# A change to a kernel

A Trainium2 kernel in raw Bass. Each change is traced through the code before it is run; then its result is given, and at the end why.

## The inputs

The reference program's inputs, by name, type and shape:

~~~text
x: float32 [32, 32, 512]
condB_coeff: float32 [32]
itok_B_0_15: int32 [32]
mask_Bx4096x4096_ik1: int32 [32, 512, 512]
L0_cond_W: float32 [512, 512]
L0_cond_b: float32 [512]
L1_cond_weights: float32 [16, 32, 32]
~~~

## The kernel

This version passes the check below.

~~~python
from contextlib import ExitStack
import concourse.bass as bass
from concourse import mybir
F32 = mybir.dt.float32
I32 = mybir.dt.int32
ALU = mybir.AluOpType
ACT = mybir.ActivationFunctionType
AX_X = mybir.AxisListType.X
P = 128
def cond_resid_kernel(
    nc: bass.Bass,
    x: bass.AP,
    coeff: bass.AP,
    cond: bass.AP,
    mask: bass.AP,
    W: bass.AP,
    bias: bass.AP,
    weights: bass.AP,
    out: bass.AP,
):
    B, S, D = x.shape
    NCOND, C, _ = weights.shape
    T = D // P
    BG = P // S
    G = B // BG
    SLOTS = 2 * BG
    LAST = G - 1
    GAP = P // NCOND
    assert S == C == 32 and T == BG == 4 and G % 2 == 0 and B * S == 2 * T * P and 2 * NCOND == C
    x_v = x.rearrange("b s d -> (b s) d").rearrange("(n p r) d -> n p (r d)", n=2, r=T)
    out_v = out.rearrange("(g b) s d -> g (b s) d", b=BG)
    mask_v = mask.rearrange("b (p t) o -> b p (t o)", p=P)
    w_v = W.rearrange("(p q) i -> p q i", q=T)
    cw_v = weights.rearrange("n c d -> n (c d)")
    with ExitStack() as ctx:
        def sb(name, shape, dt=F32):
            return ctx.enter_context(nc.sbuf_tensor(name, shape, dt))
        def pb(name, shape):
            return ctx.enter_context(nc.psum_tensor(name, shape, F32))
        def sem(name):
            return ctx.enter_context(nc.semaphore(name))
        raw = sb("raw", [P, SLOTS, T * D], I32)
        sgn = sb("sgn", [P, SLOTS, T * D])
        x_in = sgn[:, SLOTS - 2:SLOTS, :]
        ones_w = sgn[:, 0, :]
        xT = sb("xT", [P, T, B * S])
        x1 = sb("x1", [P, SLOTS, D])
        w_in = x1[:, 0:T, :]
        cw = x1[:, T:T + C * C // D, :].rearrange("n a e -> n (a e)")
        y = sb("y", [P, G, D])
        wT = sb("wT", [P, T, D])
        w2 = sb("w2", [P, B, C])
        x_now = sb("x_now", [P, 2, T, P])
        w2_now = sb("w2_now", [P, 2, BG * C])
        ident = sb("ident", [P, P])
        kq = sb("kq", [P, 1])
        ones = sb("ones", [C, P])
        row = sb("row", [1, 2 * B])
        cond_row = sb("cond_row", [1, B], I32)
        wrap = sb("wrap", [1, 2 * B])
        bias_row = sb("bias_row", [1, D])
        bias_all = sb("bias_all", [P, D])
        twice_c = sb("twice_c", [P, B])
        minus_c = sb("minus_c", [P, B])
        onehot = sb("onehot", [P, T, B])
        acc = pb("acc", [P, BG, D])
        mix = pb("mix", [P, 2, D])
        gat = pb("gat", [P, 2, D])
        mask_landed = [sem(f"mask_landed{n}") for n in range(SLOTS)]
        half_landed = [sem(f"half_landed{n}") for n in range(2)]
        w_landed = sem("w_landed")
        x_landed = [sem(f"x_landed{n}") for n in range(2)]
        small_landed = sem("small_landed")
        cw_zero = sem("cw_zero")
        cw_landed = sem("cw_landed")
        cw_ready = sem("cw_ready")
        ident_zero = sem("ident_zero")
        ident_ready = sem("ident_ready")
        ones_w_zero = sem("ones_w_zero")
        ones_w_ready = sem("ones_w_ready")
        table_step = sem("table_step")
        row_ready = sem("row_ready")
        bc_done = sem("bc_done")
        bias_done = sem("bias_done")
        bias_ready = sem("bias_ready")
        coeff_ready = sem("coeff_ready")
        onehot_ready = sem("onehot_ready")
        gather_done = sem("gather_done")
        w2_turned = sem("w2_turned")
        wT_done = sem("wT_done")
        wT_ready = sem("wT_ready")
        xtr_done = sem("xtr_done")
        xT_act = sem("xT_act")
        xT_dve = sem("xT_dve")
        staged = sem("staged")
        signs = sem("signs")
        acc_done = sem("acc_done")
        x1_ready = sem("x1_ready")
        mix_done = sem("mix_done")
        y_ready = sem("y_ready")
        stored = sem("stored")
        last_stored = sem("last_stored")
        block = ctx.enter_context(nc.Block())
        @block.sync
        def _(sp):
            sp.dma_start(w_in, w_v).then_inc(w_landed, 16)
            for n in range(2):
                sp.dma_start(x_in[:, n, :], x_v[n, :, :]).then_inc(x_landed[n], 16)
            for b in range(B - 1):
                if b >= SLOTS:
                    sp.wait_ge(acc_done, b - SLOTS + 1)
                sp.dma_start(raw[:, b % SLOTS, :], mask_v[b, :, :]).then_inc(mask_landed[b % SLOTS], 16)
            sp.wait_ge(acc_done, B - SLOTS)
            for n in range(2):
                lo = 2 * D * n
                sp.dma_start(raw[:, SLOTS - 1, lo:lo + 2 * D], mask_v[B - 1, :, lo:lo + 2 * D])\
                    .then_inc(half_landed[n], 16)
            for g in range(LAST):
                sp.wait_ge(y_ready, g + 1)
                sp.dma_start(out_v[g, :, :], y[:, g, :]).then_inc(stored, 16)
            sp.wait_ge(y_ready, G)
            sp.dma_start(out_v[LAST, 0:P - S, :], y[0:P - S, LAST, :]).then_inc(last_stored, 16)
            sp.wait_ge(y_ready, G + 1)
            sp.dma_start(out_v[LAST, P - S:P, :], y[P - S:P, LAST, :]).then_inc(last_stored, 16)
            sp.wait_ge(last_stored, 32)
            sp.wait_ge(stored, 16 * LAST)
        @block.gpsimd
        def _(pool):
            nc.gpsimd.iota(kq[:, :], [[0, 1]], base=0, channel_multiplier=1,
                           allow_small_or_imprecise_dtypes=True)
            nc.gpsimd.memset(ones[:, :], 1.0)
            nc.gpsimd.memset(ident[:, :], 0.0).then_inc(ident_zero, 1)
            pool.wait_ge(ident_zero, 1)
            nc.gpsimd.affine_select(out=ident[:, :], in_=ident[:, :], compare_op=ALU.not_equal, fill=1.0,
                                    base=0, pattern=[[-1, P]], channel_multiplier=1).then_inc(ident_ready, 1)
            nc.gpsimd.memset(ones_w, 0.0).then_inc(ones_w_zero, 1)
            pool.wait_ge(ones_w_zero, 1)
            ones_tp = ones_w.rearrange("p (t o) -> p t o", t=T)
            nc.gpsimd.affine_select(out=ones_tp, in_=ones_tp, compare_op=ALU.not_equal, fill=1.0,
                                    base=0, pattern=[[1, T], [-1, D]], channel_multiplier=T)\
                .then_inc(ones_w_ready, 1)
            pool.wait_ge(cw_landed, 16)
            nc.gpsimd.tensor_scalar(cw[:, 0:C * C:C + 1], cw[:, 0:C * C:C + 1], 1.0, None, ALU.add)\
                .then_inc(cw_ready, 1)
            for g in range(G):
                if g == 0:
                    pool.wait_ge(xT_act, 2)
                elif g == G // 2:
                    pool.wait_ge(xT_act, 3)
                    pool.wait_ge(xT_dve, 1)
                if g >= 2:
                    pool.wait_ge(mix_done, 2 * g - 2)
                nc.gpsimd.tensor_copy(x_now[:, g % 2, :, :], xT[:, :, P * g:P * g + P]).then_inc(staged, BG // 2)
                if g == 0:
                    pool.wait_ge(w2_turned, 2)
                if g >= 2:
                    pool.wait_ge(y_ready, g - 1)
                nc.gpsimd.tensor_copy(w2_now[:, g % 2, :].rearrange("p (b d) -> p b d", b=BG),
                                      w2[:, BG * g:BG * g + BG, :]).then_inc(staged, BG // 2)
        @block.scalar
        def _(act):
            act.dma_start(cond_row[:, :], cond.unsqueeze(0)).then_inc(small_landed, 16)
            act.dma_start(row[:, B:2 * B], coeff.unsqueeze(0)).then_inc(small_landed, 16)
            act.dma_start(bias_row[:, :], bias.unsqueeze(0)).then_inc(small_landed, 16)
            act.wait_ge(cw_zero, 1)
            act.dma_start(cw[0:P:GAP, :], cw_v).then_inc(cw_landed, 16)
            def copy_x(n, t, banks):
                act.wait_ge(xtr_done, T * n + t + 2)
                nc.scalar.activation(xT[:, t:t + 2, D * n:D * n + D], banks, ACT.Copy).then_inc(xT_act, 1)
            copy_x(0, 0, mix[:, :, :])
            copy_x(0, 2, gat[:, :, :])
            copy_x(1, 0, acc[:, 0:2, :])
            act.wait_ge(bias_done, 1)
            nc.scalar.activation(bias_all[:, :], gat[:, 0, :], ACT.Copy).then_inc(bias_ready, 1)
            def evacuate(b):
                act.wait_ge(acc_done, b + 1)
                return nc.scalar.activation(x1[:, b % SLOTS, :], acc[:, b % BG, :], ACT.Copy)
            def convert_slice(b, t):
                lo = D * t
                return nc.scalar.activation(sgn[:, b % SLOTS, lo:lo + D], raw[:, b % SLOTS, lo:lo + D], ACT.Identity,
                                            bias=minus_c[:, b:b + 1], scale=twice_c[:, b:b + 1])
            for b in range(B - 4):
                evacuate(b).then_inc(x1_ready, 1)
            evacuate(B - 4)
            act.wait_ge(mask_landed[SLOTS - 2], 16 * (B // SLOTS))
            convert_slice(B - 2, T - 1).then_inc(x1_ready, 1)
            evacuate(B - 3)
            act.wait_ge(half_landed[0], 16)
            convert_slice(B - 1, 1).then_inc(x1_ready, 1)
            evacuate(B - 2).then_inc(x1_ready, 1)
            evacuate(B - 1).then_inc(x1_ready, 1)
        @block.vector
        def _(dve):
            nc.vector.memset(cw, 0.0).then_inc(cw_zero, 1)
            dve.wait_ge(small_landed, 48)
            nc.vector.tensor_scalar(wrap[:, 0:B], cond_row[:, :], 0.0, float(NCOND), ALU.is_lt, ALU.mult)\
                .then_inc(table_step, 1)
            dve.wait_ge(table_step, 1)
            nc.vector.tensor_tensor(wrap[:, B:2 * B], cond_row[:, :], wrap[:, 0:B], ALU.add)\
                .then_inc(table_step, 1)
            dve.wait_ge(table_step, 2)
            nc.vector.tensor_scalar(row[:, 0:B], wrap[:, B:2 * B], 0.0, float(NCOND - 1), ALU.max, ALU.min)\
                .then_inc(row_ready, 1)
            dve.wait_ge(bc_done, 1)
            nc.vector.tensor_scalar(onehot[:, :, :], gat[:, 1, 0:B].unsqueeze(1).to_broadcast([P, T, B]),
                                    float(GAP), kq[:, 0:1], ALU.mult, ALU.is_equal).then_inc(onehot_ready, 1)
            nc.vector.tensor_scalar(twice_c[:, :], gat[:, 1, B:2 * B], 2.0, None, ALU.mult).then_inc(coeff_ready, 1)
            nc.vector.tensor_scalar(minus_c[:, :], gat[:, 1, B:2 * B], -1.0, None, ALU.mult).then_inc(coeff_ready, 1)
            dve.wait_ge(ones_w_ready, 1)
            for t in range(0, T, 2):
                dve.wait_ge(wT_done, t + 2)
                nc.vector.tensor_tensor(wT[:, t:t + 2, :], acc[:, t:t + 2, :],
                                        ones_w.rearrange("p (t o) -> p t o", t=T)[:, t:t + 2, :], ALU.add)\
                    .then_inc(wT_ready, 1)
            dve.wait_ge(xtr_done, 2 * T)
            nc.vector.tensor_copy(xT[:, 2:T, D:2 * D], acc[:, 2:T, :]).then_inc(xT_dve, 1)
            for n in range(2):
                dve.wait_ge(gather_done, 1)
                nc.vector.transpose(
                    w2[:, :, n * NCOND:n * NCOND + NCOND].rearrange("p b d -> p d b"),
                    mix[:, n, :].rearrange("p (d c) -> p d c", c=C)).then_inc(w2_turned, 1)
            def convert(b, t0, t1):
                lo, hi = D * t0, D * t1
                return nc.vector.tensor_scalar(sgn[:, b % SLOTS, lo:hi], raw[:, b % SLOTS, lo:hi],
                                               twice_c[:, b:b + 1], minus_c[:, b:b + 1], ALU.mult, ALU.add)
            def finish(g, p0, p1):
                nc.vector.scalar_tensor_tensor(y[p0:p1, g, :], bias_all[p0:p1, :], gat[p0:p1, g % 2, 0:1],
                                               mix[p0:p1, g % 2, :], ALU.mult, ALU.add).then_inc(y_ready, 1)
            dve.wait_ge(coeff_ready, 2)
            for b in range(B - 1):
                dve.wait_ge(mask_landed[b % SLOTS], 16 * (b // SLOTS) + 16)
                convert(b, 0, T if b < B - 2 else T - 1).then_inc(signs, 1)
                if b == BG:
                    dve.wait_ge(bias_ready, 1)
                if b % BG == 0 and b > 0:
                    dve.wait_ge(mix_done, 2 * (b // BG))
                    finish(b // BG - 1, 0, P)
            dve.wait_ge(half_landed[0], 16)
            convert(B - 1, 0, 1)
            dve.wait_ge(half_landed[1], 16)
            convert(B - 1, 2, T).then_inc(signs, 1)
            dve.wait_ge(mix_done, 2 * G - 1)
            finish(LAST, 0, P - S)
            dve.wait_ge(mix_done, 2 * G)
            finish(LAST, P - S, P)
        @block.tensor
        def _(pe):
            pe.wait_ge(ident_ready, 1)
            pe.wait_ge(w_landed, 16)
            for t in range(T):
                for q in range(T):
                    last = nc.tensor.transpose(acc[:, t, :].rearrange("p (a q) -> p q a", q=T)[:, q, :],
                                               w_in[:, q, :].rearrange("p (a t) -> p t a", t=T)[:, t, :],
                                               ident[:, :])
                last.then_inc(wT_done, 1)
            pe.wait_ge(row_ready, 1)
            nc.tensor.matmul(gat[:, 1, 0:2 * B], ones[0:1, :], row[:, :], start=True, stop=True).then_inc(bc_done, 1)
            def transpose_x(n, t, bank):
                for r in range(T):
                    last = nc.tensor.transpose(bank.rearrange("p (i r) -> p r i", r=T)[:, r, :],
                                               x_in[:, n, D * r:D * r + D].rearrange("p (a t) -> p t a", t=T)[:, t, :],
                                               ident[:, :])
                last.then_inc(xtr_done, 1)
            pe.wait_ge(x_landed[0], 16)
            transpose_x(0, 0, mix[:, 0, :])
            transpose_x(0, 1, mix[:, 1, :])
            transpose_x(0, 2, gat[:, 0, :])
            pe.wait_ge(onehot_ready, 1)
            pe.wait_ge(coeff_ready, 2)
            transpose_x(0, 3, gat[:, 1, :])
            pe.wait_ge(x_landed[1], 16)
            pe.wait_ge(wT_ready, 2)
            for t in range(T):
                transpose_x(1, t, acc[:, t, :])
            pe.wait_ge(xT_act, 2)
            nc.tensor.matmul(gat[:, 0, :], ones[0:1, :], bias_row[:, :], start=True, stop=True).then_inc(bias_done, 1)
            pe.wait_ge(cw_ready, 1)
            for n in range(2):
                last = nc.tensor.matmul(
                    mix[:, n, :], onehot[:, :, :].rearrange("n t b -> n (t b)"),
                    cw.rearrange("n (c d) -> n d c", c=C)[:, n * NCOND:n * NCOND + NCOND, :],
                    start=True, stop=True)
            last.then_inc(gather_done, 1)
            def linear(g, j):
                for t in range(T):
                    nc.tensor.matmul(acc[S * t:S * t + S, j, :], x_now[:, g, t, S * j:S * j + S], wT[:, t, :],
                                     start=True, stop=False)
            def signed(g, j):
                for t in range(T):
                    last = nc.tensor.matmul(acc[S * t:S * t + S, j, :], x_now[:, g, t, S * j:S * j + S],
                                            sgn[:, BG * g + j, D * t:D * t + D], start=False, stop=True)
                last.then_inc(acc_done, 1)
            def second(g, j):
                return nc.tensor.matmul(mix[S * j:S * j + S, g, :], w2_now[:, g, C * j:C * j + C],
                                        x1[:, BG * g + j, :], start=True, stop=True)
            pe.wait_ge(xT_act, 3)
            pe.wait_ge(xT_dve, 1)
            pe.wait_ge(bias_ready, 1)
            with nc.Fori(0, B, SLOTS, engines=bass.OrderedEngineSet([pe.engine]), hint_back_edge=True) as turn:
                for g in range(2):
                    first = BG * g
                    pe.wait_ge(staged, turn + (first + BG // 2))
                    for j in range(BG):
                        linear(g, j)
                        if j >= 2:
                            pe.wait_ge(x1_ready, turn + (first + j - 1))
                        pe.wait_ge(signs, turn + (first + j + 1))
                        signed(g, j)
                    pe.wait_ge(staged, turn + (first + BG))
                    nc.tensor.matmul(gat[:, g, 0:1], w2_now[0:C, g, :], ones[0:C, 0:1], start=True, stop=True)
                    pe.wait_ge(x1_ready, turn + (first + BG - 1))
                    for j in range(BG - 1):
                        last = second(g, j)
                    last.then_inc(mix_done, 1)
                    pe.wait_ge(x1_ready, turn + (first + BG))
                    second(g, BG - 1).then_inc(mix_done, 1)
_INS = ["x", "condB_coeff", "itok_B_0_15", "mask_Bx4096x4096_ik1", "L0_cond_W", "L0_cond_b", "L1_cond_weights"]
def kernel(**inputs):
    import numpy as _np
    import concourse.bacc as _bacc
    from concourse import mybir as _mybir
    from concourse.bass_utils import run_bass_kernel_spmd as _run
    nc = _bacc.Bacc("TRN2", target_bir_lowering=False, num_devices=1)
    arrays, args = {}, []
    for name in _INS:
        a = _np.ascontiguousarray(inputs[name])
        arrays[f"in_{name}_dram"] = a
        args.append(nc.dram_tensor(f"in_{name}_dram", a.shape, _mybir.dt.from_np(a.dtype), kind="ExternalInput").ap())
    out = nc.dram_tensor("out_dram", inputs["x"].shape, _mybir.dt.float32, kind="ExternalOutput").ap()
    cond_resid_kernel(nc, *args, out)
    r = _run(nc, [arrays], core_ids=[0])
    return r.results[0]["out_dram"]
~~~

## The check

Each version is built for the chip and then run in the instruction-level simulator with its race detector on. The run must end, and the outputs must be finite and agree with the reference within bounds. A version can fail by a data race, a semaphore race, a deadlock, NaN or inf, wrong values, a read of memory that it has not written, or a refusal by the build. The simulator fills memory that was never written with NaN and refuses most reads of bytes that still belong to an earlier tile. The race detector takes semaphore waits and drains, with what follows from them, as order. Queue order serves between TensorE's matmuls and transposes, except in the row-tile case below; on another engine it does not order a compute instruction's write after an earlier compute instruction's read, whatever the distance. It also counts as data races, when nothing orders them, two engines on one PSUM bank and 32-partition quadrant, reads included; two matmuls from different row tiles of one tiling mode into one bank and quadrant; and two Pool instructions in which different Q7 cores both read or both write the same 16 partitions, the cores being counted from each operand's start partition. A wait on an engine's compute instruction covers its earlier compute instructions. Most reads of SBUF or PSUM bytes last written under another tensor's name are refused, padding included.

## Change 1, to the kernel above

~~~diff
--- before.py
+++ after.py
@@ -25,6 +25,7 @@
     G = B // BG
     SLOTS = 2 * BG
     LAST = G - 1
+    HALF = D // 2
     GAP = P // NCOND
     assert S == C == 32 and T == BG == 4 and G % 2 == 0 and B * S == 2 * T * P and 2 * NCOND == C
     x_v = x.rearrange("b s d -> (b s) d").rearrange("(n p r) d -> n p (r d)", n=2, r=T)
@@ -91,7 +92,6 @@
         wT_ready = sem("wT_ready")
         xtr_done = sem("xtr_done")
         xT_act = sem("xT_act")
-        xT_dve = sem("xT_dve")
         staged = sem("staged")
         signs = sem("signs")
         acc_done = sem("acc_done")
@@ -119,10 +119,13 @@
                 sp.wait_ge(y_ready, g + 1)
                 sp.dma_start(out_v[g, :, :], y[:, g, :]).then_inc(stored, 16)
             sp.wait_ge(y_ready, G)
-            sp.dma_start(out_v[LAST, 0:P - S, :], y[0:P - S, LAST, :]).then_inc(last_stored, 16)
-            sp.wait_ge(y_ready, G + 1)
-            sp.dma_start(out_v[LAST, P - S:P, :], y[P - S:P, LAST, :]).then_inc(last_stored, 16)
-            sp.wait_ge(last_stored, 32)
+            sp.dma_start(out_v[LAST, 0:P // 2, :], y[0:P // 2, LAST, :]).then_inc(last_stored, 16)
+            for n in range(2):
+                lo = HALF * n
+                sp.wait_ge(y_ready, G + 1 + n)
+                sp.dma_start(out_v[LAST, P // 2:P, lo:lo + HALF], y[P // 2:P, LAST, lo:lo + HALF])\
+                    .then_inc(last_stored, 16)
+            sp.wait_ge(last_stored, 48)
             sp.wait_ge(stored, 16 * LAST)
         @block.gpsimd
         def _(pool):
@@ -133,6 +136,15 @@
             pool.wait_ge(ident_zero, 1)
             nc.gpsimd.affine_select(out=ident[:, :], in_=ident[:, :], compare_op=ALU.not_equal, fill=1.0,
                                     base=0, pattern=[[-1, P]], channel_multiplier=1).then_inc(ident_ready, 1)
+            pool.wait_ge(small_landed, 48)
+            nc.gpsimd.tensor_scalar(wrap[:, 0:B], cond_row[:, :], 0.0, float(NCOND), ALU.is_lt, ALU.mult)\
+                .then_inc(table_step, 1)
+            pool.wait_ge(table_step, 1)
+            nc.gpsimd.tensor_tensor(wrap[:, B:2 * B], cond_row[:, :], wrap[:, 0:B], ALU.add)\
+                .then_inc(table_step, 1)
+            pool.wait_ge(table_step, 2)
+            nc.gpsimd.tensor_scalar(row[:, 0:B], wrap[:, B:2 * B], 0.0, float(NCOND - 1), ALU.max, ALU.min)\
+                .then_inc(row_ready, 1)
             nc.gpsimd.memset(ones_w, 0.0).then_inc(ones_w_zero, 1)
             pool.wait_ge(ones_w_zero, 1)
             ones_tp = ones_w.rearrange("p (t o) -> p t o", t=T)
@@ -146,15 +158,12 @@
                 if g == 0:
                     pool.wait_ge(xT_act, 2)
                 elif g == G // 2:
-                    pool.wait_ge(xT_act, 3)
-                    pool.wait_ge(xT_dve, 1)
+                    pool.wait_ge(xT_act, 4)
                 if g >= 2:
-                    pool.wait_ge(mix_done, 2 * g - 2)
+                    pool.wait_ge(y_ready, g - 1)
                 nc.gpsimd.tensor_copy(x_now[:, g % 2, :, :], xT[:, :, P * g:P * g + P]).then_inc(staged, BG // 2)
                 if g == 0:
                     pool.wait_ge(w2_turned, 2)
-                if g >= 2:
-                    pool.wait_ge(y_ready, g - 1)
                 nc.gpsimd.tensor_copy(w2_now[:, g % 2, :].rearrange("p (b d) -> p b d", b=BG),
                                       w2[:, BG * g:BG * g + BG, :]).then_inc(staged, BG // 2)
         @block.scalar
@@ -170,37 +179,21 @@
             copy_x(0, 0, mix[:, :, :])
             copy_x(0, 2, gat[:, :, :])
             copy_x(1, 0, acc[:, 0:2, :])
+            copy_x(1, 2, acc[:, 2:T, :])
             act.wait_ge(bias_done, 1)
             nc.scalar.activation(bias_all[:, :], gat[:, 0, :], ACT.Copy).then_inc(bias_ready, 1)
-            def evacuate(b):
+            def evacuate(b, lo, hi):
                 act.wait_ge(acc_done, b + 1)
-                return nc.scalar.activation(x1[:, b % SLOTS, :], acc[:, b % BG, :], ACT.Copy)
-            def convert_slice(b, t):
-                lo = D * t
-                return nc.scalar.activation(sgn[:, b % SLOTS, lo:lo + D], raw[:, b % SLOTS, lo:lo + D], ACT.Identity,
-                                            bias=minus_c[:, b:b + 1], scale=twice_c[:, b:b + 1])
-            for b in range(B - 4):
-                evacuate(b).then_inc(x1_ready, 1)
-            evacuate(B - 4)
-            act.wait_ge(mask_landed[SLOTS - 2], 16 * (B // SLOTS))
-            convert_slice(B - 2, T - 1).then_inc(x1_ready, 1)
-            evacuate(B - 3)
-            act.wait_ge(half_landed[0], 16)
-            convert_slice(B - 1, 1).then_inc(x1_ready, 1)
-            evacuate(B - 2).then_inc(x1_ready, 1)
-            evacuate(B - 1).then_inc(x1_ready, 1)
+                return nc.scalar.activation(x1[:, b % SLOTS, lo:hi], acc[:, b % BG, lo:hi], ACT.Copy)
+            for b in range(0, B, BG):
+                evacuate(b, 0, D)
+                evacuate(b + 1, 0, D).then_inc(x1_ready, 1)
+                evacuate(b + 2, 0, D).then_inc(x1_ready, 1)
+                evacuate(b + 3, 0, HALF).then_inc(x1_ready, 1)
+                evacuate(b + 3, HALF, D).then_inc(x1_ready, 1)
         @block.vector
         def _(dve):
             nc.vector.memset(cw, 0.0).then_inc(cw_zero, 1)
-            dve.wait_ge(small_landed, 48)
-            nc.vector.tensor_scalar(wrap[:, 0:B], cond_row[:, :], 0.0, float(NCOND), ALU.is_lt, ALU.mult)\
-                .then_inc(table_step, 1)
-            dve.wait_ge(table_step, 1)
-            nc.vector.tensor_tensor(wrap[:, B:2 * B], cond_row[:, :], wrap[:, 0:B], ALU.add)\
-                .then_inc(table_step, 1)
-            dve.wait_ge(table_step, 2)
-            nc.vector.tensor_scalar(row[:, 0:B], wrap[:, B:2 * B], 0.0, float(NCOND - 1), ALU.max, ALU.min)\
-                .then_inc(row_ready, 1)
             dve.wait_ge(bc_done, 1)
             nc.vector.tensor_scalar(onehot[:, :, :], gat[:, 1, 0:B].unsqueeze(1).to_broadcast([P, T, B]),
                                     float(GAP), kq[:, 0:1], ALU.mult, ALU.is_equal).then_inc(onehot_ready, 1)
@@ -212,8 +205,6 @@
                 nc.vector.tensor_tensor(wT[:, t:t + 2, :], acc[:, t:t + 2, :],
                                         ones_w.rearrange("p (t o) -> p t o", t=T)[:, t:t + 2, :], ALU.add)\
                     .then_inc(wT_ready, 1)
-            dve.wait_ge(xtr_done, 2 * T)
-            nc.vector.tensor_copy(xT[:, 2:T, D:2 * D], acc[:, 2:T, :]).then_inc(xT_dve, 1)
             for n in range(2):
                 dve.wait_ge(gather_done, 1)
                 nc.vector.transpose(
@@ -223,26 +214,26 @@
                 lo, hi = D * t0, D * t1
                 return nc.vector.tensor_scalar(sgn[:, b % SLOTS, lo:hi], raw[:, b % SLOTS, lo:hi],
                                                twice_c[:, b:b + 1], minus_c[:, b:b + 1], ALU.mult, ALU.add)
-            def finish(g, p0, p1):
-                nc.vector.scalar_tensor_tensor(y[p0:p1, g, :], bias_all[p0:p1, :], gat[p0:p1, g % 2, 0:1],
-                                               mix[p0:p1, g % 2, :], ALU.mult, ALU.add).then_inc(y_ready, 1)
+            def finish(g, p0, p1, lo, hi):
+                nc.vector.scalar_tensor_tensor(y[p0:p1, g, lo:hi], bias_all[p0:p1, lo:hi], gat[p0:p1, g % 2, 0:1],
+                                               mix[p0:p1, g % 2, lo:hi], ALU.mult, ALU.add).then_inc(y_ready, 1)
             dve.wait_ge(coeff_ready, 2)
             for b in range(B - 1):
                 dve.wait_ge(mask_landed[b % SLOTS], 16 * (b // SLOTS) + 16)
-                convert(b, 0, T if b < B - 2 else T - 1).then_inc(signs, 1)
-                if b == BG:
-                    dve.wait_ge(bias_ready, 1)
+                convert(b, 0, T).then_inc(signs, 1)
                 if b % BG == 0 and b > 0:
-                    dve.wait_ge(mix_done, 2 * (b // BG))
-                    finish(b // BG - 1, 0, P)
+                    dve.wait_ge(mix_done, 3 * (b // BG))
+                    finish(b // BG - 1, 0, P, 0, D)
             dve.wait_ge(half_landed[0], 16)
-            convert(B - 1, 0, 1)
+            convert(B - 1, 0, 2)
             dve.wait_ge(half_landed[1], 16)
             convert(B - 1, 2, T).then_inc(signs, 1)
-            dve.wait_ge(mix_done, 2 * G - 1)
-            finish(LAST, 0, P - S)
-            dve.wait_ge(mix_done, 2 * G)
-            finish(LAST, P - S, P)
+            dve.wait_ge(mix_done, 3 * G - 2)
+            finish(LAST, 0, P // 2, 0, D)
+            dve.wait_ge(mix_done, 3 * G - 1)
+            finish(LAST, P // 2, P, 0, HALF)
+            dve.wait_ge(mix_done, 3 * G)
+            finish(LAST, P // 2, P, HALF, D)
         @block.tensor
         def _(pe):
             pe.wait_ge(ident_ready, 1)
@@ -290,30 +281,36 @@
                     last = nc.tensor.matmul(acc[S * t:S * t + S, j, :], x_now[:, g, t, S * j:S * j + S],
                                             sgn[:, BG * g + j, D * t:D * t + D], start=False, stop=True)
                 last.then_inc(acc_done, 1)
-            def second(g, j):
-                return nc.tensor.matmul(mix[S * j:S * j + S, g, :], w2_now[:, g, C * j:C * j + C],
-                                        x1[:, BG * g + j, :], start=True, stop=True)
-            pe.wait_ge(xT_act, 3)
-            pe.wait_ge(xT_dve, 1)
+            def second(g, j, lo, hi):
+                return nc.tensor.matmul(mix[S * j:S * j + S, g, lo:hi], w2_now[:, g, C * j:C * j + C],
+                                        x1[:, BG * g + j, lo:hi], start=True, stop=True)
+            pe.wait_ge(xT_act, 4)
             pe.wait_ge(bias_ready, 1)
             with nc.Fori(0, B, SLOTS, engines=bass.OrderedEngineSet([pe.engine]), hint_back_edge=True) as turn:
                 for g in range(2):
                     first = BG * g
                     pe.wait_ge(staged, turn + (first + BG // 2))
-                    for j in range(BG):
+                    for j in range(2):
                         linear(g, j)
-                        if j >= 2:
-                            pe.wait_ge(x1_ready, turn + (first + j - 1))
                         pe.wait_ge(signs, turn + (first + j + 1))
                         signed(g, j)
+                    linear(g, 2)
+                    linear(g, 3)
+                    pe.wait_ge(signs, turn + (first + 3))
+                    signed(g, 2)
                     pe.wait_ge(staged, turn + (first + BG))
                     nc.tensor.matmul(gat[:, g, 0:1], w2_now[0:C, g, :], ones[0:C, 0:1], start=True, stop=True)
-                    pe.wait_ge(x1_ready, turn + (first + BG - 1))
-                    for j in range(BG - 1):
-                        last = second(g, j)
-                    last.then_inc(mix_done, 1)
-                    pe.wait_ge(x1_ready, turn + (first + BG))
-                    second(g, BG - 1).then_inc(mix_done, 1)
+                    pe.wait_ge(x1_ready, turn + (first + 1))
+                    second(g, 0, 0, D)
+                    second(g, 1, 0, D).then_inc(mix_done, 1)
+                    pe.wait_ge(signs, turn + (first + 4))
+                    signed(g, 3)
+                    pe.wait_ge(x1_ready, turn + (first + 2))
+                    second(g, 2, 0, D)
+                    pe.wait_ge(x1_ready, turn + (first + 3))
+                    second(g, 3, 0, HALF).then_inc(mix_done, 1)
+                    pe.wait_ge(x1_ready, turn + (first + 4))
+                    second(g, 3, HALF, D).then_inc(mix_done, 1)
 _INS = ["x", "condB_coeff", "itok_B_0_15", "mask_Bx4096x4096_ik1", "L0_cond_W", "L0_cond_b", "L1_cond_weights"]
 def kernel(**inputs):
     import numpy as _np
~~~

### Trace

1. Hunks in order; asserts give B=32, S=32, D=512, T=BG=4, G=8, SLOTS=8, LAST=7, GAP=8.
 - `HALF` = 256. `xT_dve` dropped.
 - SP: the tail store of `y` is cut in three, on `y_ready` 8, 9, 10; `last_stored` to 48.
 - Pool: takes over the three `wrap`/`row` operations (`table_step`, `row_ready`); waits `xT_act` 4; the `x_now` copy waits `y_ready` instead of `mix_done`.
 - ACT: adds `copy_x(1, 2, acc[:, 2:T, :])`; loses the `sgn` slices; the evacuation of each group's fourth batch is halved.
 - DVE: loses the table steps, the xT copy and the `bias_ready` wait; `finish` gets column bounds; `mix_done` counts three per group.
 - PE: new order in the loop; `second` gets column bounds; three `mix_done` increments per group on `mix` bank g.

2. Table steps on Pool. `pool.wait_ge(small_landed, 48)` is the full count of three DMAs, so `cond_row` and the upper half of `row` have landed. `table_step` 1 and 2 separate the dependent operations, all of which start at partition 0 in SBUF. The operands are int32 and fp32 with fp32 output; GpSimd has no PSUM operand here. The Trainium skill does not say that a mixed-dtype elementwise operation is refused on this engine, and it describes the ordinary elementwise path as computing in fp32. A small doubt remains. PE reads `row` after `row_ready`, and `bias_row` is covered by the same chain. No cycle: the small DMAs precede ACT's wait on `cw_zero`, and DVE's memset waits for nothing.

3. The removed DVE waits. DVE still reads `gat` bank 1 after `bc_done`, and PE had waited for `ident_ready`, which covers the earlier iota of `kq`. Does `convert(0,...)` overwrite `ones_w` (sgn slot 0) before the wT adds have read it? DVE waits for `gather_done`; PE reached that matmul after `pe.wait_ge(wT_ready, 2)`. The same chain covers PE's reads of `x_in` in slots 6 and 7. Closed.

4. `bias_ready` removed from DVE. finish(0) follows `mix_done` 3, which PE reaches after `pe.wait_ge(bias_ready, 1)` before the loop. ACT wrote `bias_all` before that increment. Closed.

5. `copy_x(1, 2, ...)` waits for `xtr_done` 4+2+2=8, the total of two by four transposes. It is the fourth `xT_act`. PE waits for 4 before any `linear` writes acc banks 2 and 3. Pool at g=4 waits for 4 before reading the second half of xT. The bias matmul needs only 2. No cycle.

6. Acc banks under the new PE order. Group 0: linear 0, signs 1, signed 0, linear 1, signs 2, signed 1, linear 2, linear 3, signs 3, signed 2. Could linear 2 or 3 of group 1 meet ACT still reading batch 2 or 3? Group 0 ends with `pe.wait_ge(x1_ready, turn + (first + 4))`, value 4, met by `evacuate(3, HALF, D)`; all reads are over. Group 7: first + turn = 28, so the last wait is 32, and ACT issues 8*4=32 increments. The start flags of linear 2 and 3 fall in different banks, so neither clears the other's group.

7. x1 and its counts. Group 0: value 1 arrives with batch 1's evacuation, covering the unsignalled batch 0; `second` 0 and 1 may run. Value 2 is batch 2, 3 the low half of batch 3, 4 the high half. Each `second` waits for its own value. ACT rewriting x1 slot 0 for batch 8 waits for `acc_done` 9, after PE's seconds of group 0. Matmuls complete in program order by the Trainium skill's tensor page. Closed.

8. Pool staging. For g=2 both copies now follow `y_ready` 1, which is finish(0), itself after `mix_done` 3. By then PE has finished all reads of `x_now` slot 0 and `w2_now` slot 0. For g=7, `y_ready` 6 covers group 5. The same wait, through `staged`, holds PE off `mix` bank g and `gat` bank g until the earlier finish has read them. At b=4 DVE issues convert 4 before waiting for `mix_done` 3, which needs signs only to 4: no deadlock.

9. Last mask batch. Half 0 carries columns 0 to 2D, and `convert(B - 1, 0, 2)` reads exactly those; half 1 carries the rest. `signs` reaches 31+1=32. SP waited for `acc_done` 24, so slot 7's previous user, batch 23, is finished.

10. The last finishes. Group 7 uses `mix` bank 1, and its increments are values 22, 23 and 24. `finish(LAST, 0, P // 2, 0, D)` waits for 22, after `second` 0 and 1; it reads quadrants 0 and 1. PE then writes quadrants 2 and 3. Same bank, different quadrants: closed.

11. Next, `dve.wait_ge(mix_done, 3 * G - 1)` is 23, met by `second(g, 3, 0, HALF).then_inc(mix_done, 1)`. DVE then runs `finish(LAST, P // 2, P, 0, HALF)`, reading `mix[64:128, 1, 0:256]`, quadrants 2 and 3 of bank 1. PE meanwhile waits only for `x1_ready` 32 and issues `second(g, 3, HALF, D)`, which writes `mix[96:128, 1, 256:512]`, quadrant 3 of the same bank. Does anything order the two? The write needs only ACT's high-half evacuation, which waits for `acc_done` 32. The read needs only value 23; the value 24 that would cover the write is awaited after the read is issued. No edge exists either way.

12. Do disjoint columns help? The bank is 2 KiB, 512 fp32, so both halves lie in one bank. The Trainium skill's PSUM page states that two engines on one bank and 32-partition quadrant at once collide, even at disjoint columns. The check counts that as a data race. The earlier tail cut at P - S = 96, so its early read stopped before quadrant 3; the new cut runs by columns inside quadrant 3. For groups 0 to 6, finish waits for a full 3*(g+1), so only the tail is exposed.

13. Remaining values: the second start flag in quadrant 3 clears bits but not the low half's data. `y_ready` totals 7+3=10, the SP waits are 8, 9, 10, and three stores give 48. `gat` bank 1 is written before value 22. No miscount.

14. The forecast is a data race: the unordered pair of step 11, present on every schedule, in PSUM bank `mix` 1, quadrant 3. The mixed-dtype Pool operation of step 2 is a weak second, as a refusal by the build. Values and counts otherwise hold.

Verdict before the run: it fails with a data race (chance of passing: 4 in 100).

### Result

The version was refused by the build.

~~~text
AssertionError: tensor_tensor on nc.gpsimd: add with in0 dt.int32, in1 dt.float32 and out dt.float32 has no Pool-engine datapath: with a floating-point out the Pool engine runs only pow, or add, subtract and mult on floating-point inputs (neuron-cc: NCC_IBIR766 "the Pool engine only supports pow/add/subtract/mult for float TensorTensor", or NCC_IXCG966 / NCC_IXCG083 when in0 is a 32- or 64-bit integer); use nc.vector.tensor_tensor
  line 327, in kernel: cond_resid_kernel(nc, *args, out)
  line 130, in cond_resid_kernel: @block.gpsimd
  line 143, in _: nc.gpsimd.tensor_tensor(wrap[:, B:2 * B], cond_row[:, :], wrap[:, 0:B], ALU.add)\
~~~

## Trying a fix

The message refuses the Pool add that step 2 let through: `in0` is `cond_row` (int32), while `wrap[:, 0:B]` and the output are float32. With a float output Pool refuses an add whose `in0` is a 32- or 64-bit integer. The change moved this add from DVE. The repair can supply the condition numbers as float32 on Pool, so the table steps stay there. A `tensor_copy` into `wrap[:, B:2 * B]` does so, and the `table_step` 1 wait covers it. Separately, the race of step 11 is hidden behind the refusal: the 3G - 1 = 23 wait lets DVE read quadrant 3 of `mix` bank 1 while PE may write columns 256 to 511 there. That wait must be for 24; all eight PSUM banks are taken, so another bank is not free.

~~~diff
--- before.py
+++ after.py
@@ -138,8 +138,9 @@
                                     base=0, pattern=[[-1, P]], channel_multiplier=1).then_inc(ident_ready, 1)
             pool.wait_ge(small_landed, 48)
+            nc.gpsimd.tensor_copy(wrap[:, B:2 * B], cond_row[:, :])
             nc.gpsimd.tensor_scalar(wrap[:, 0:B], cond_row[:, :], 0.0, float(NCOND), ALU.is_lt, ALU.mult)\
                 .then_inc(table_step, 1)
             pool.wait_ge(table_step, 1)
-            nc.gpsimd.tensor_tensor(wrap[:, B:2 * B], cond_row[:, :], wrap[:, 0:B], ALU.add)\
+            nc.gpsimd.tensor_tensor(wrap[:, B:2 * B], wrap[:, B:2 * B], wrap[:, 0:B], ALU.add)\
                 .then_inc(table_step, 1)
             pool.wait_ge(table_step, 2)
@@ -231,5 +232,5 @@
             dve.wait_ge(mix_done, 3 * G - 2)
             finish(LAST, 0, P // 2, 0, D)
-            dve.wait_ge(mix_done, 3 * G - 1)
+            dve.wait_ge(mix_done, 3 * G)
             finish(LAST, P // 2, P, 0, HALF)
             dve.wait_ge(mix_done, 3 * G)
~~~

The Pool add now has three float32 operands, and the wait for 24 puts PE's last write before both quadrant 3 reads. Every count stays: `table_step` 2, `mix_done` 24, `y_ready` 10. The new risk is a refusal of the int32 to float32 copy, or of the max and min step that the build had not reached. The first `tensor_scalar` on int32 was accepted, so that risk looks small. Chance of passing: 86 in 100.

The patched version passed the check.

The run confirms that Pool accepts the int32 to float32 copy, the float add and the max and min step; the patched version was not run on a chip. The patch cures both faults, though no run tested the `mix_done` hunk alone. It gives up the low-half `finish` overlapping the high-half `second`. "That wait must be for 24" is too strong: a read of partitions 64 to 95 could precede that write.

## Why change 1 failed

The build's message supplies the deciding rule: with a floating-point out, an add on Pool is refused when in0 is a 32- or 64-bit integer. Before the change the add stood in the vector block, where this dtype mix is accepted.

The second fault falls under the Trainium skill's PSUM page: two engines may not touch one bank and 32-partition quadrant at once, even at disjoint columns. The old tail's early read stopped before partition 96.

On a chip. The build refuses this version, so no program exists and nothing reaches a chip.

The trace in hindsight. Step 2 went wrong. It noted "The operands are int32 and fp32 with fp32 output" and passed the operation with "A small doubt remains". It leaned on the ordinary elementwise path computing in fp32. That describes arithmetic and does not settle which dtype mixes Pool accepts. The Trainium skill's GPSIMD page gives the exact integer add where both inputs and the output share one 32-bit integer dtype, so this mix lay outside it.

Step 14 then ranked the doubt as "a weak second", although a build refusal precedes any race.

The pair in steps 11 and 12 recounts correctly: value 23 releases a read of `mix` bank 1, quadrant 3, while `second(g, 3, HALF, D)` is unordered with it. No run reported that race, since the refused version never reached the simulator.

To carry over. When a `tensor_tensor` is put on Pool, write down the dtypes of in0, in1 and out from their declarations. Settle such a build doubt before any race, since the build is met first.
